# A change to a kernel

A Trainium2 kernel in raw Bass. Each change is traced through the code before it is run; then its result is given, and at the end why.

## The inputs

The reference program's inputs, by name, type and shape:

~~~text
x: float32 [8, 512, 256]
ctx_1024: float32 [8, 1024, 256]
mask_1x1xSxS2_bk1: bool [1, 1, 512, 1024]
L0_xattn_w_q: float32 [256, 1024]
L0_xattn_w_k: float32 [256, 1024]
L0_xattn_w_v: float32 [256, 1024]
L0_xattn_w_o: float32 [1024, 256]
L0_ffn_kernel: float32 [256, 256]
L0_ffn_bias: float32 [256]
L0_ffn_a: float32 [256, 16]
L0_ffn_b: float32 [16, 256]
~~~

## The kernel

This version passes the check below. Parts that the changes do not touch are left out, as marked.

~~~python
import concourse.bass as bass
from concourse import mybir
from contextlib import ExitStack
fp32 = mybir.dt.float32
fp16 = mybir.dt.float16
i32 = mybir.dt.int32
u8 = mybir.dt.uint8
ALU = mybir.AluOpType
ACT = mybir.ActivationFunctionType
AX = mybir.AxisListType
P = 128
EPS = 1e-5
QMAX = 7.0
ROUND = 1.5 * 2.0 ** 23
LOWEST = -3.0e38
MASKED = -1.0e30
WINDOW = 160
# ... lines 18 to 20 left out
def xattn_ffn(nc, x, ctx_in, mask, w_q, w_k, w_v, w_o, kern, bias, lora_a, lora_b, out):
    B, S, D = x.shape
    K = ctx_in.shape[1]
    HD = w_q.shape[1]
    DH = 64
    H = HD // DH
    R = lora_a.shape[1]
    ST, KT, DT, HT = S // P, K // P, D // P, HD // P
    NG = H // GROUP
    PV_BEHIND, HALF_BUFS, TURN_BUFS = 3, 3, 4
# ... lines 31 to 40 left out
    with es:
        def sb(name, shape, dt=fp32):
            return es.enter_context(nc.sbuf_tensor(name, shape, dt))
        def sem(name):
            return es.enter_context(nc.semaphore(name))
# ... lines 46 to 59 left out
        span = sb("span", [P, 20])
# ... lines 61 to 65 left out
        class Layout:
            def __init__(self):
                self.at = 0
            def take(self, shape, dt=fp32):
                n = 1
                for s in shape:
                    n *= s
                words = n if dt in (fp32, i32) else n // 2
                a = arena[:, self.at:self.at + words]
                self.at += words
                assert self.at * 4 <= ARENA, self.at * 4
                if dt != fp32:
                    a = a.bitcast(dt)
                names = [f"a{i}" for i in range(len(shape))]
                if len(shape) == 1:
                    return a
                return a.rearrange(f"p ({' '.join(names)}) -> p {' '.join(names)}",
                                   **{m: s for m, s in zip(names[1:], shape[1:])})
        g = Layout()
        wq = g.take([DT, HD])
        wk = g.take([DT, HD])
        wv = g.take([DT, HD])
        wo = g.take([HT, D])
        g_mask = g.take([ST, K])
# ... lines 90 to 92 left out
        g_xT = g.take([DT, S])
        g_cT = g.take([DT, K])
        g_qT = g.take([HT, S])
        g_kT = g.take([HT, K])
        g_v = g.take([KT, H, DH + 1])
        g_s = g.take([K])
        g_p = g.take([K])
        g_pT = g.take([KT, P])
        g_o = g.take([HD])
        g_oT = g.take([HT, P])
# ... lines 103 to 109 left out
        g_x1 = g.take([D])
        g_x1b = g.take([D])
        g_x2 = g.take([D])
        g_x2T = g.take([DT, P])
        g_y = g.take([2, D])
# ... lines 115 to 122 stand in the diff
        f_ffn_hi = f.take([DT, D], fp16)
        f_ffn_lo = f.take([DT, D], fp16)
        c_in = [f.take([D]) for _ in range(2)]
# ... lines 126 to 131 stand in the diff
        cT_lo = f.take([DT, WINDOW], fp16)
        rT_hi = f.take([DT, P], fp16)
        rT_lo = f.take([DT, P], fp16)
        f_k = [f.take([2, HT, WINDOW], fp16) for _ in range(2)]
        v_hi = [f.take([H, DH + 1], fp16) for _ in range(2)]
        v_lo = [f.take([H, DH + 1], fp16) for _ in range(2)]
        vr = [f.take([H, DH + 1], fp16) for _ in range(2)]
        vs_hi = f.take([H, DH + 1], fp16)
        vs_lo = f.take([H, DH + 1], fp16)
# ... lines 141 to 153 stand in the diff
        f_raw.at = f.at
        raw_w = [raw_q, raw_k, raw_v, f_raw.take([DT * HD])]
        attn = [f.take([HD]) for _ in range(2)]
        lora_at = Layout()
        lora_at.at = f.at
        lora = lora_at.take([DT, D])
        oT_hi = f.take([HT, P], fp16)
        oT_lo = f.take([HT, P], fp16)
# ... lines 162 to 164 left out
        x2T_hi = f.take([DT, P], fp16)
        x2T_lo = f.take([DT, P], fp16)
# ... lines 167 to 180 left out
        MIXED, FIRST, END, START, T0, T1, T2, SLOT, HEAD = 0, 1, 2, 3, 4, 5, 6, 8, 10
        KEEP, REST_KEEP, REST_ROW, LEAD = 11, 12, 13, 14
        ps_a = es.enter_context(nc.psum_tensor("ps_a", [P, 2, 1024], fp32))
        gp_s = ps_a
        ps_b = [es.enter_context(nc.psum_tensor(f"ps_b{i}", [P, 512], fp32)) for i in range(4)]
        gp_t = ps_b[0:2]
        gp_o, gp_w = ps_b[2], ps_b[3]
        p_scores = [ps_a[:, i, :].rearrange("p (i n) -> p i n", i=2) for i in range(2)]
        p_max = [p_scores[i][:, 0, 2 * WINDOW:2 * WINDOW + GROUP] for i in range(2)]
# ... lines 190 to 196 stand in the diff
        ffn_loaded = sem("ffn_loaded")
        mask_loaded = sem("mask_loaded")
        mask_cast = sem("mask_cast")
        counted = sem("counted")
        setup_dve = sem("setup_dve")
# ... lines 202 to 244 left out
        split_lo = [sem(f"split_lo{i}") for i in range(4)]
        scaled = sem("scaled")
# ... lines 247 to 258 left out
        item_made = sem("item_made")
        item_hi = sem("item_hi")
        item_done = sem("item_done")
# ... lines 262 to 278 left out
        ITEMS = []
        for d in range(DT):
            ITEMS.append(("xT", d, 0))
        for d in range(DT):
            for c in range(K // 512):
                ITEMS.append(("cT", d, c))
        for m in range(HT):
            ITEMS.append(("q", m, 0))
        for m in range(HT):
            for c in range(K // 512):
                ITEMS.append(("k", m, c))
        for t in range(KT):
            for c in range(HD // 512):
                ITEMS.append(("v", t, c))
        NI = len(ITEMS)
        assert NI % 2 == 0
        NU = ST * H
        TAIL = 5
        def item_evacuation(eng, kind, i, j, src, copy, scale_copy):
            if kind == "xT":
                return copy(g_xT[:, i, :], src[:, :])
            if kind == "cT":
                return copy(g_cT[:, i, j * 512:(j + 1) * 512], src[:, :])
            if kind == "q":
                return scale_copy(g_qT[:, i, :], src[:, :])
            if kind == "k":
# ... lines 305 to 311 left out
        LANES = 3
        QUADS = B // GROUP
        PROJ = [["c", "x0"], [], ["x1"], ["k0", "k1"],
                ["k2", "k3"], [], ["q0"], ["q1"],
                ["q2", "q3"], [], ["q4"], ["q5"],
                ["q6", "q7"], [], ["v0"], ["v1"]]
        QUAD_ITEMS = {5: "h", 7: "r0", 11: "r1"}
# ... lines 319 to 325 stand in the diff
            if k % (NS * GROUP) // NS == 2 and k < LAST - GROUP * NS and k % NS in QUAD_ITEMS:
                proj.append(QUAD_ITEMS[k % NS])
            late = [(name, k // NG - back) for name, back in LATE[k % NG] if 0 <= k // NG - back < NT]
            return proj, late
        items_at, hi_at = [len(ALL_PROJ)], [len(ALL_PROJ)]
        for k in range(SLOTS):
            proj, late = slot_items(k)
            assert len(proj) + len(late) <= LANES
            items_at.append(items_at[k] + len(proj) + len(late))
            hi_at.append(hi_at[k] + len(proj) + sum(name in SPLIT for name, _ in late))
        class Slot:
            def __init__(self, k):
                self.k = k
                self.u, self.batch, self.par = k % NS, k // NS, k // NS % 2
# ... lines 340 to 344 left out
            def bank(self, i):
                return (items_at[self.k] + i) % LANES
# ... lines 347 to 350 left out
        class Start:
            k, batch, par, proj = -1, -1, 1, ALL_PROJ
            def item(self, i, more=0):
                return i + more
            hi_item = item
            def bank(self, i):
                return i % LANES
        W_ORDER = (0, 1, 2, 3)
# ... lines 359 to 369 stand in the diff
                dve.wait_ge(ffn_steps, done)
            dve.wait_ge(ffn_max_all, 1)
            link(nc.vector.tensor_scalar(ffn_scale[:, 2:3], ffn_scale[:, 1:2], 1.0 / QMAX, None, ALU.mult), 1)
            link(nc.vector.reciprocal(ffn_scale[:, 3:4], ffn_scale[:, 2:3]), 2)
            link(nc.vector.tensor_scalar(ffn_t[:, :, :], ffn_w[:, :, :], ffn_scale[:, 3:4], ROUND, ALU.mult, ALU.add), 3)
        def ffn_weights(dve):
            def link(ins, done):
                ins.then_inc(ffn_steps, 1)
                dve.wait_ge(ffn_steps, done)
            link(nc.vector.tensor_scalar(ffn_w[:, :, :], ffn_t[:, :, :], ROUND, QMAX, ALU.subtract, ALU.min), 4)
            link(nc.vector.tensor_scalar(ffn_t[:, :, :], ffn_w[:, :, :], -8.0, ffn_scale[:, 2:3], ALU.max, ALU.mult), 5)
            dve.wait_ge(lora_copied, 1)
            nc.vector.tensor_tensor(ffn_w[:, :, :], ffn_t[:, :, :], lora, ALU.add).then_inc(ffn_made, 1)
        def rest_ready(batch):
            quad = batch // GROUP
            if quad == 0:
                return ALL_PROJ.index("h") + 1
            k = (quad * GROUP - 2) * NS + next(u for u in QUAD_ITEMS if QUAD_ITEMS[u] == "h")
            return items_at[k] + slot_items(k)[0].index("h") + 1
        def values_ready(batch):
            quad = batch // GROUP
            if quad == 0:
                return ALL_PROJ.index("r1") + 1
            k = (quad * GROUP - 2) * NS + next(u for u in QUAD_ITEMS if QUAD_ITEMS[u] == "r1")
            return items_at[k] + slot_items(k)[0].index("r1") + 1
        def fast_sp(sp):
# ... lines 396 to 402 left out
            def rest_values(batch):
                sp.wait_ge(item_done, values_ready(batch))
                if batch >= 2:
                    sp.wait_ge(pv_made, (batch - 1) * NS)
                rows = slice(REST * (batch % GROUP), REST * (batch % GROUP + 1))
                for i, src in enumerate((vs_hi, vs_lo, vs_hi)):
                    sp.dma_start(vr[batch % 2][REST * i:REST * (i + 1)], src[rows]).then_inc(vr_loaded[batch % 2], 16)
            def slot(s):
# ... lines 411 to 415 left out
                if s.u == 4 and s.batch + 1 < B:
                    rest_values(s.batch + 1)
                if s.u == 1 and s.norm_ahead:
                    sp.wait_ge(xn_made, ST * (s.batch + 2))
                    sp.dma_start(x_in, x_v[s.batch + 2]).then_inc(x_loaded, 16)
# ... lines 421 to 443 left out
        def fast_pool(pool):
            def norm(n):
# ... lines 446 to 448 left out
                nc.gpsimd.tensor_tensor(ln_shift, ln_minus, ln_rstd, ALU.mult).then_inc(ln_rstd_made, 1)
            def rest_parts(i):
                return p_half[i][:, 2].rearrange("p e (c k) -> p e c k", c=P // REST)
            def split_probs(k):
# ... lines 453 to 456 left out
                main, rest = probs[k % 2][:, :, 0:P], probs[k % 2][:, :, P:WINDOW]
# ... lines 458 to 460 left out
                nc.gpsimd.tensor_copy(rests[:, :, 0:2, :], rest.unsqueeze(2).broadcast_to([P, GROUP, 2, REST])) \
                    .then_inc(p_hi_made, 1)
                pool.wait_ge(p_hi_made, 2 * k + 1)
                nc.gpsimd.tensor_tensor(lo_main, main, hi_main, ALU.subtract)
# ... lines 465 to 470 stand in the diff
            split_probs(0)
            split_low(nc.gpsimd, 3)
            norm(2)
            def slot(s):
# ... lines 475 to 477 left out
                if s.g == 2 and 0 <= tile < NT:
# ... lines 479 to 481 left out
                    nc.gpsimd.tensor_tensor(t_shift, t_minus, t_rstd, ALU.mult).then_inc(t_rstd_made, 1)
                    nc.gpsimd.tensor_tensor(x1b[tile % 2], x1, bias_all[:, :], ALU.add).then_inc(x1b_made, 1)
                if s.u == 1 and s.norm_ahead:
                    pool.wait_ge(item_made, ALL_PROJ.index("c") + 1 if s.batch == 0 else items_at[s.k - 1 - NS] + 1)
                    gather(s.batch + 2)
                if s.u == 2 and s.batch % GROUP == 1 and s.batch < B - GROUP:
                    pool.wait_ge(item_made, rest_ready(s.batch))
                    gather_rest(s.batch // GROUP + 1)
                if s.u == 11 and s.norm_ahead:
                    norm(s.batch + 3)
            for k in range(SLOTS):
                slot(Slot(k))
        def high(act, i):
            act.wait_ge(raw_loaded[i], 16)
            nc.scalar.activation(w_hi[i], raw_w[i], ACT.Copy, scale=WS).then_inc(split_hi, 1)
        def rescale(act, i):
            act.wait_ge(split_hi, W_ORDER.index(i) + 1)
            nc.scalar.activation(raw_w[i], raw_w[i], ACT.Copy, scale=WS).then_inc(scaled, 1)
        def fast_act(act):
            def item(s, i, name):
                par = 1 - s.par
                kind, j = name[0], int(name[1:] or 0)
                act.wait_ge(item_made, s.item(i, 1))
                bank = p_item[s.bank(i)]
                if kind == "c":
                    own = slice(REST * ((s.batch + 1) % GROUP), REST * ((s.batch + 1) % GROUP + 1))
                    ins = nc.scalar.activation(cT_hi[:, :, 0:P], bank[:, 0:D].rearrange("p (d k) -> p d k", d=DT),
                                               ACT.Copy)
                    act.wait_ge(item_done, rest_ready(s.batch + 1))
                    nc.scalar.activation(cT_hi[:, :, P:WINDOW], rT_hi[:, :, own], ACT.Copy)
                    ins = nc.scalar.activation(cT_lo[:, :, P:WINDOW], rT_lo[:, :, own], ACT.Copy)
                elif kind == "h":
                    ins = nc.scalar.activation(rT_hi, bank[:, 0:D].rearrange("p (d k) -> p d k", d=DT), ACT.Copy)
                elif kind == "x":
                    ins = nc.scalar.activation(xT_hi[:, j, :], bank[:, :], ACT.Copy)
# ... lines 517 to 521 left out
                elif kind == "v":
                    n = H // 2
                    ins = nc.scalar.activation(v_hi[par][:, n * j:n * (j + 1), 0:DH],
                                               bank[:, :].rearrange("p (h d) -> p h d", h=n), ACT.Copy,
                                               scale=span[:, KEEP:KEEP + 1])
                elif kind == "r":
                    n = H // 2
                    if s.k >= 0:
                        for i in range(2):
                            act.wait_ge(vr_loaded[i], 16 * 3 * ((s.batch + 2) // 2))
                    ins = nc.scalar.activation(vs_hi[:, n * j:n * (j + 1), 0:DH],
                                               bank[:, :].rearrange("p (h d) -> p h d", h=n), ACT.Copy,
                                               scale=span[:, REST_KEEP:REST_KEEP + 1])
                else:
                    ins = nc.scalar.activation(f_q[par][:, 0, j, :], bank[:, :], ACT.Copy)
                ins.then_inc(item_hi, 1)
# ... lines 538 to 546 left out
            def norm_apply(t, n):
                act.wait_ge(ln_rstd_made, n)
                nc.scalar.activation(xn[:, t, :], x_in[:, t, :], ACT.Identity, bias=ln_shift[:, t:t + 1],
                                     scale=ln_rstd[:, t:t + 1]).then_inc(xn_made, 1)
            def tail_item(s, i, name):
                act.wait_ge(item_made, s.item(i, 1))
                bank = p_item[s.bank(i)]
# ... lines 554 to 558 left out
                ins.then_inc(item_hi, 1)
# ... lines 560 to 574 left out
            def slot(s):
# ... lines 576 to 582 left out
                if s.k == 4:
                    act.wait_ge(ffn_made, 1)
                    nc.scalar.activation(f_ffn_hi, ffn_w[:, :, :], ACT.Copy).then_inc(split_hi, 1)
# ... lines 586 to 594 left out
        def fast_dve(dve):
            links = [0]
            def link(ins):
                links[0] += 1
                ins.then_inc(f_chain, 1)
                dve.wait_ge(f_chain, links[0])
            start = Start()
            dve.sem_inc(out_stored[0], 16)
            dve.sem_inc(out_stored[1], 16)
# ... lines 604 to 608 left out
            def norm_var():
# ... lines 610 to 614 left out
                nc.vector.tensor_scalar(ln_var, ln_mv[:, :, 1], EPS, None, ALU.add).then_inc(ln_var_made, 1)
            def item(s, i, name):
                par = 1 - s.par
                kind, j = name[0], int(name[1:] or 0)
                dve.wait_ge(item_hi, s.hi_item(i, 1))
                bank = p_item[s.bank(i)]
# ... lines 621 to 649 left out
                ins.then_inc(item_done, 1)
            def maxima(k):
# ... lines 652 to 656 left out
                nc.vector.tensor_scalar(neg_max[k % 2], p_max[k % 2], F_EXP, None, ALU.mult).then_inc(max_made, 1)
            for i, name in enumerate(ALL_PROJ):
# ... lines 659 to 665 left out
                if name == "v0":
# ... lines 667 to 671 left out
                    nc.vector.tensor_scalar(vs_hi[:, :, DH], ones_h[:, 0:H], span[:, REST_KEEP:REST_KEEP + 1], None,
                                            ALU.mult).then_inc(keep_made, 1)
# ... lines 674 to 677 left out
            def tail_item(s, i, name, tile):
                bank = p_item[s.bank(i)]
                if name in SPLIT:
                    split_before = sum(other in SPLIT for other, _ in s.late[:i - len(s.proj)])
                    dve.wait_ge(item_hi, s.hi_item(len(s.proj) + split_before, 1))
                else:
                    dve.wait_ge(item_made, s.item(i, 1))
                if name[0] == "o":
                    m = slice(HT // 2 * int(name[1]), HT // 2 * (int(name[1]) + 1))
                    nc.vector.tensor_tensor(oT_lo[:, m, :].rearrange("p t q -> p (t q)"), bank[:, :],
                                            oT_hi[:, m, :].rearrange("p t q -> p (t q)"), ALU.subtract) \
                        .then_inc(item_done, 1)
                elif name == "n":
                    nc.vector.tensor_tensor(x2T_lo.rearrange("p t q -> p (t q)"), bank[:, 0:D],
                                            x2T_hi.rearrange("p t q -> p (t q)"), ALU.subtract).then_inc(item_done, 1)
                elif name == "w":
# ... lines 694 to 696 left out
                    nc.vector.scalar_tensor_tensor(out=x1, in0=bank[:, 0:D], scalar=1.0 / (WS * WS),
                                                   in1=x_res[:, tile % 2], op0=ALU.mult, op1=ALU.add) \
                        .then_inc(item_done, 1)
                    dve.wait_ge(item_done, s.item(i, 1))
# ... lines 701 to 703 left out
                    nc.vector.tensor_scalar(t_minus, t_mv[:, 0:1], -1.0, None, ALU.mult)
                    nc.vector.tensor_scalar(t_var, t_mv[:, 1:2], EPS, None, ALU.add).then_inc(t_var_made, 1)
                else:
                    dve.wait_ge(x1b_made, tile + 1)
                    dve.wait_ge(out_stored[tile % 2], 16 * (tile // 2 + 1))
                    nc.vector.tensor_tensor(y[:, tile % 2], bank[:, 0:D], x1b[tile % 2], ALU.add).then_inc(out_made, 1)
                    dve.wait_ge(out_made, tile + 1)
                    dve.sem_inc(item_done, 1)
            def slot(s):
                k = s.k - PV_BEHIND - 1
                if 0 <= k < LAST:
# ... lines 715 to 717 left out
                    nc.vector.tensor_tensor(
                        attn[k // NG % 2][:, k % NG * GROUP * DH:(k % NG + 1) * GROUP * DH]
                        .rearrange("p (h d) -> p h d", h=GROUP),
                        out_bank[:, :, 0:DH], inv_sum[k % 2].unsqueeze(2).broadcast_to([P, GROUP, DH]), ALU.mult) \
# ... lines 722 to 724 left out
                if b:
                    for i, name in enumerate(b.proj[:first]):
# ... lines 727 to 733 left out
                if s.k == 5:
                    dve.wait_ge(split_hi, 5)
                    nc.vector.tensor_tensor(f_ffn_lo, ffn_w[:, :, :], f_ffn_hi, ALU.subtract).then_inc(ffn_split, 1)
                if b:
                    for i, name in enumerate(b.proj[first:]):
                        item(b, first + i, name)
                    for i, (name, tile) in enumerate(b.late):
                        tail_item(b, len(b.proj) + i, name, tile)
                if s.norm_ahead and s.u in (9, 10):
                    for t in range(ST // 2 * (s.u - 9), ST // 2 * (s.u - 8)):
                        norm_stats(t, 16 * (s.batch + 3))
                if s.norm_ahead and s.u == 11:
# ... lines 746 to 751 stand in the diff
            def halves(dst, terms, first=True, last=True):
                n = 3 * len(terms)
                for j, (a_hi, a_lo, b_hi, b_lo) in enumerate(terms):
                    for i, (a, c) in enumerate(((a_hi, b_hi), (a_hi, b_lo), (a_lo, b_hi))):
                        at = 3 * j + i
                        mm = nc.tensor.matmul(dst, a, c, start=(first and at == 0), stop=(last and at == n - 1))
                return mm
            def claim(s, i):
                if s.k >= 0 or i >= LANES:
                    pe.wait_ge(item_done, s.item(i, 1 - LANES))
                return p_item[s.bank(i)]
            def item(s, i, name):
                kind, j = name[0], int(name[1:] or 0)
                bank = claim(s, i)
                if kind == "c":
                    b = s.batch + 1
                    pe.wait_ge(gathered[b % 2], 16 * (b // 2 + 1))
                    for d in range(DT):
                        mm = nc.tensor.transpose(bank[:, d * P:(d + 1) * P], c_in[b % 2][:, d * P:(d + 1) * P],
                                                 ident[:, :])
                elif kind == "h":
                    pe.wait_ge(rest_gathered, 16 * ((s.batch + 2) // GROUP + 1))
                    for d in range(DT):
                        mm = nc.tensor.transpose(bank[:, d * P:(d + 1) * P], c_rest[:, d * P:(d + 1) * P], ident[:, :])
                elif kind == "x":
                    pe.wait_ge(xn_made, ST * (s.batch + 2))
                    for t in range(ST):
                        mm = nc.tensor.transpose(bank[:, t * P:(t + 1) * P], xn[:, t, j * P:(j + 1) * P], ident[:, :])
                elif kind == "k":
                    a, z = K_TILES * j, K_TILES * (j + 1)
                    for m in range(a, z):
                        cols = slice(m * P, (m + 1) * P)
# ... lines 784 to 790 stand in the diff
                else:
                    high, low = (cT_hi, cT_lo) if kind == "v" else (rT_hi, rT_lo)
                    cols = slice(j * 512, (j + 1) * 512)
                    mm = halves(bank[:, :], [(high[:, d, 0:P], low[:, d, 0:P], wt(2, 0)[:, d, cols],
                                              wt(2, 1)[:, d, cols]) for d in range(DT)])
                mm.then_inc(item_made, 1)
            def queries_done(batch, grp):
                last = f"q{2 * grp + 1}"
                if batch == 0:
                    return max(ALL_PROJ.index(last), ALL_PROJ.index(f"k{grp}")) + 1
                u = next(u for u in range(NS) if last in PROJ[u])
                return Slot((batch - 1) * NS + u).item(PROJ[u].index(last), 1)
            def scores(k):
                par, t, grp = k // NS % 2, k % NS // NG, k % NG
                if t == 0:
                    pe.wait_ge(item_done, queries_done(k // NS, grp))
                if k >= 2:
# ... lines 808 to 814 stand in the diff
                    for q_half, k_half in ((0, 0), (0, 1), (1, 0)):
                        for e in range(2):
                            own = slice(e * DH, (e + 1) * DH)
                            mm = nc.tensor.matmul(p_scores[k % 2][:, e, i * WINDOW:(i + 1) * WINDOW],
                                                  f_q[par][own, q_half, m, t * P:(t + 1) * P],
# ... lines 820 to 822 left out
            def weighted_values(k):
# ... lines 824 to 831 left out
                turn, cols = pT[k % TURN_BUFS], DH + 1
                for e in range(GROUP):
                    h, dst = grp * GROUP + e, p_out[:, e * cols:(e + 1) * cols]
# ... lines 835 to 839 left out
            for i, name in enumerate(ALL_PROJ):
                if i < len(AHEAD):
                    continue
                if name in ("k0", "v0"):
                    pe.wait_ge(split_lo[{"k0": 1, "v0": 2}[name]], 1)
                if name == "k0":
                    pe.wait_ge(item_done, ALL_PROJ.index("c") + 1)
                item(start, i, name)
                if name == "k1":
                    scores(0)
                if name == "k2":
                    scores(1)
            pe.wait_ge(keep_made, 1)
            def tail_item(s, i, name, tile):
                bank = claim(s, i)
                if name[0] == "o":
                    pe.wait_ge(attn_made, NG * tile + (2 if name == "o0" else 4))
                    for m in range(HT // 2):
                        c = int(name[1]) * HT // 2 + m
                        mm = nc.tensor.transpose(bank[:, m * P:(m + 1) * P],
                                                 attn[tile % 2][:, c * P:(c + 1) * P], ident[:, :])
                elif name == "w":
                    if tile == 0:
                        pe.wait_ge(split_lo[3], 1)
                    pe.wait_ge(item_done, items_at[s.k - 1])
                    mm = halves(bank[:, 0:D], [(oT_hi[:, m, :], oT_lo[:, m, :], wt(3, 0)[:, m, :],
                                                wt(3, 1)[:, m, :]) for m in range(HT)])
                elif name == "n":
                    pe.wait_ge(x2_made, tile + 1)
                    for d in range(DT):
                        mm = nc.tensor.transpose(bank[:, d * P:(d + 1) * P], x2[:, d * P:(d + 1) * P], ident[:, :])
                else:
                    if tile == 0:
                        pe.wait_ge(ffn_split, 1)
                    pe.wait_ge(item_done, items_at[s.k - 1])
                    mm = halves(bank[:, 0:D], [(x2T_hi[:, d, :], x2T_lo[:, d, :], f_ffn_hi[:, d, :],
                                                f_ffn_lo[:, d, :]) for d in range(DT)])
                mm.then_inc(item_made, 1)
            def slot(s):
# ... lines 879 to 882 left out
                for i, name in enumerate(s.proj):
                    item(s, i, name)
                for i, (name, tile) in enumerate(s.late):
                    tail_item(s, len(s.proj) + i, name, tile)
            for k in range(SLOTS):
                slot(Slot(k))
        def after_setup(eng):
            for i in range(4):
# ... lines 891 to 897 stand in the diff
            eng.wait_ge(item_hi, len(AHEAD))
            eng.wait_ge(lora_copied, 1)
            eng.wait_ge(bias_copied, 1)
            eng.wait_ge(ffn_made, 1)
            eng.wait_ge(xn_made, ST)
# ... lines 903 to 915 left out
        def general_pool(pool):
            after_setup(pool)
            nc.gpsimd.memset(g_v[:, :, :, DH:DH + 1], 1.0).then_inc(g_ones, 1)
            with pool.Fori(0, B) as b:
                pool.wait_ge(g_var, b * (ST + 1) + 1)
                nc.gpsimd.tensor_tensor(rstd[:, :], var_eps[:, :], neg_half[:, :], ALU.pow).then_inc(g_rstd, 1)
                for t in range(ST):
# ... lines 923 to 926 left out
                    nc.gpsimd.tensor_tensor(g_x1b[:, :], g_x1[:, :], bias_all[:, :], ALU.add).then_inc(g_x1b_made, 1)
        def general_act(act):
            after_setup(act)
            act.sem_inc(y_stored[0], 16)
            act.sem_inc(y_stored[1], 16)
            with act.Fori(0, B) as b:
                for n in range(1, NI, 2):
                    kind, i, j = ITEMS[n]
                    act.wait_ge(g_item_made, b * NI + (n + 1))
                    item_evacuation(act, kind, i, j, gp_t[1],
                                    lambda o, s: nc.scalar.activation(o, s, ACT.Copy),
                                    lambda o, s: nc.scalar.activation(o, s, ACT.Copy, scale=SCALE)) \
                        .then_inc(g_item_act, 1)
                for u in range(NU):
# ... lines 941 to 944 left out
                    nc.scalar.activation(g_pT[:, KT // 2:KT, :].rearrange("p t q -> p (t q)"), gp_t[1][:, :],
                                         ACT.Copy).then_inc(g_pT_act, 1)
        def general_dve(dve):
# ... lines 948 to 953 left out
            nc.vector.tensor_scalar(g_mask, g_mask, MASKED, None, ALU.mult).then_inc(g_setup, 1)
# ... lines 955 to 957 left out
            nc.vector.tensor_scalar(g_nan, g_nan, MASKED, 0.0, ALU.mult, ALU.mult).then_inc(g_setup, 1)
            dve.wait_ge(g_setup, 4)
            LINKS = ST + 1 + NU + ST * 2
            with dve.Fori(0, B) as b:
                chain[0] = 0
                base = b * LINKS
                def link(ins, apart=False):
                    chain[0] += 1
                    ins.then_inc(g_dve, 1)
                    dve.wait_ge(g_dve, base + chain[0])
                    if apart:
                        nc.vector.memset(wait_slot[:, :], 0.0)
# ... lines 970 to 976 left out
                nc.vector.tensor_scalar(var_eps[:, :], mean_var[:, :, 1], EPS, None, ALU.add).then_inc(g_var, 1)
                dve.wait_ge(g_rstd, b * (ST + 1) + 1)
                for t in range(ST):
                    nc.vector.tensor_scalar(g_xn[:, t, :], g_x[:, t, :], mean_var[:, t, 0:1], rstd[:, t:t + 1],
                                            ALU.subtract, ALU.mult).then_inc(g_xn_made, 1)
                for n in range(0, NI, 2):
                    kind, i, j = ITEMS[n]
# ... lines 984 to 987 left out
                def mask_scores(u):
# ... lines 989 to 995 left out
                    nc.vector.tensor_scalar(g_max[:, 1:2], g_max[:, 0:1], -1.0, None, ALU.mult).then_inc(g_masked, 1)
                def norm_heads(u):
# ... lines 998 to 1002 left out
                    nc.vector.tensor_scalar(g_o[:, h * DH:(h + 1) * DH], gp_o[:, 0:DH], g_inv[:, :],
                                            g_nan[:, u // H:u // H + 1], ALU.mult, ALU.add).then_inc(g_o_made, 1)
                mask_scores(0)
                for u in range(NU):
# ... lines 1007 to 1012 left out
                    if u % H == H - 1:
# ... lines 1014 to 1028 left out
                        nc.vector.tensor_scalar(g_x2[:, :], g_x1[:, :], mean_var[:, 0, 0:1], rstd[:, 0:1],
                                                ALU.subtract, ALU.mult).then_inc(g_x2_made, 1)
# ... lines 1031 to 1039 left out
        def general_pe(pe):
# ... lines 1041 to 1043 left out
            pe.sem_inc(g_item_dve, 1)
            pe.sem_inc(g_item_act, 1)
            pe.sem_inc(g_probs, 1)
            pe.sem_inc(g_masked, 1)
            pe.sem_inc(y_made, 1)
            pe.sem_inc(g_probsT, 1)
            pe.sem_inc(g_o_made, 1)
            with pe.Fori(0, B) as b:
# ... lines 1052 to 1092 left out
                for u in range(NU):
# ... lines 1094 to 1108 left out
                    if u % H == H - 1:
# ... lines 1110 to 1122 left out
                        for m in range(HT):
                            mm = nc.tensor.matmul(gp_w[:, 0:D], g_oT[:, m, :], wo[:, m, :], start=(m == 0),
                                                  stop=(m == HT - 1))
# ... lines 1126 to 1137 left out
        def path(eng, fast, general):
            eng.wait_ge(setup_done, 1)
            with eng.If(eng.value_load(flag[0:1, 0:1], min_val=0, max_val=1)):
                fast(eng)
            with eng.Else():
                general(eng)
        @block.sync
        def _(sp):
            sp.dma_start(mask_u8[:, :, :], mask_v).then_inc(mask_loaded, 16)
            sp.dma_start(x_in, x_v[0]).then_inc(x_loaded, 16)
            for i in W_ORDER:
                sp.dma_start(raw_w[i].rearrange("p (t n) -> p t n", t=HT if i == 3 else DT),
# ... lines 1150 to 1154 left out
        def _(pool):
# ... lines 1156 to 1162 left out
            nc.gpsimd.iota(key_no, pattern=[[1, K]], base=0, channel_multiplier=0,
                           allow_small_or_imprecise_dtypes=True).then_inc(consts_made, 1)
            nc.gpsimd.iota(key_left, pattern=[[-1, K]], base=K, channel_multiplier=0,
                           allow_small_or_imprecise_dtypes=True).then_inc(consts_made, 1)
            nc.gpsimd.iota(batch_row[:, :, :], pattern=[[K, B], [0, 2]], base=0, channel_multiplier=0,
                           allow_small_or_imprecise_dtypes=True).then_inc(consts_made, 1)
            nc.gpsimd.iota(span[:, SLOT:SLOT + 1], pattern=[[0, 1]], base=0, channel_multiplier=1,
                           allow_small_or_imprecise_dtypes=True).then_inc(consts_made, 1)
# ... lines 1171 to 1178 stand in the diff
            gather_rest(0)
            split_low(nc.gpsimd, 1)
            path(pool, fast_pool, general_pool)
        @block.scalar
        def _(act):
# ... lines 1184 to 1188 left out
            for t in range(ST - 1, ST):
                nc.scalar.activation(mask_h[:, t, :], mask_u8[:, t, :], ACT.Copy).then_inc(mask_cast, 1)
            def query_high(j):
                i = ALL_PROJ.index(f"q{j}")
                act.wait_ge(item_made, i + 1)
                nc.scalar.activation(f_q[0][:, 0, j, :], p_item[i % LANES][:, :], ACT.Copy).then_inc(item_hi, 1)
            high(act, 0)
            act.wait_ge(aT_made, 1)
            nc.scalar.activation(aT[:, :], p_bias[0:R, 0:D], ACT.Copy).then_inc(aT_copied, 1)
# ... lines 1198 to 1214 stand in the diff
            query_high(5)
            path(act, fast_act, general_act)
        @block.vector
        def _(dve):
            steps = [0]
            def link(ins):
                steps[0] += 1
                ins.then_inc(setup_dve, 1)
                dve.wait_ge(setup_dve, steps[0])
# ... lines 1224 to 1233 left out
            nc.vector.tensor_scalar(ln_var, ln_mv[:, :, 1], EPS, None, ALU.add).then_inc(ln_var_made, 1)
            def col(i):
                return span[:, i:i + 1]
            dve.wait_ge(ffn_loaded, 64)
            nc.vector.tensor_reduce(ffn_scale[:, 0:1], ffn_w[:, :, :].rearrange("p t n -> p (t n)"), AX.X, ALU.max,
                                    apply_absolute_value=True).then_inc(ffn_max_part, 1)
            dve.wait_ge(consts_made, 7)
            link(nc.vector.tensor_scalar(col(T0), col(SLOT), 1.0 / REST, -0.5 * (REST - 1) / REST, ALU.mult,
# ... lines 1242 to 1256 stand in the diff
                nc.vector.tensor_tensor(f_q[0][:, 1, j, :], p_item[i % LANES][:, :], f_q[0][:, 0, j, :],
# ... lines 1258 to 1300 stand in the diff
            dve.wait_ge(ffn_max_spread, 1)
            nc.vector.tensor_copy(ffn_scale[:, 1:2], p_max_all).then_inc(ffn_max_all, 1)
            path(dve, fast_dve, general_dve)
        @block.tensor
        def _(pe):
            pe.wait_ge(consts_made, 7)
            pe.wait_ge(mask_cast, ST)
            for c in range(K // 512):
                for t in range(ST):
                    mm = nc.tensor.matmul(ps_a[:, 0, c * 512:(c + 1) * 512], ones_h[:, :],
# ... lines 1311 to 1318 left out
            for j in range(DT):
                for t in range(ST):
                    mm = nc.tensor.transpose(p_item[j][:, t * P:(t + 1) * P], xn[:, t, j * P:(j + 1) * P], ident[:, :])
                mm.then_inc(item_made, 1)
            pe.wait_ge(aT_copied, 1)
            for d in range(DT):
                mm = nc.tensor.matmul(p_lora[:, d * D:(d + 1) * D], aT[:, d * P:(d + 1) * P], b_sb[:, :],
                                      start=True, stop=True)
# ... lines 1327 to 1345 stand in the diff
            for j in range(1, 4):
                query(j)
            pe.wait_ge(ffn_max_row, 1)
            nc.tensor.matmul(p_max_all, ones_row[:, :], ffn_scale[0:1, 1:2], start=True, stop=True) \
                .then_inc(ffn_max_spread, 1)
# ... lines 1351 to 1356 left out
def kernel(**inputs):
# ... lines 1358 to 1363 left out
    for name in _INS:
        a = _np.ascontiguousarray(inputs[name])
        arrays[f"in_{name}_dram"] = a
        args.append(nc.dram_tensor(f"in_{name}_dram", a.shape, _mybir.dt.from_np(a.dtype), kind="ExternalInput").ap())
    for i, (shape, dtype) in enumerate(_OUTS):
        dt = _mybir.dt.from_np(_np.dtype(dtype))
        args.append(nc.dram_tensor(f"out_{i}_dram", shape, dt, kind="ExternalOutput").ap())
# ... lines 1371 to 1374 left out
~~~

## The check

Each version is built for the chip and then run in the instruction-level simulator with its race detector on. The run must end, and the outputs must be finite and agree with the reference within bounds. A version can fail by a data race, a semaphore race, a deadlock, NaN or inf, wrong values, a read of memory that it has not written, or a refusal by the build. The simulator fills memory that was never written with NaN and refuses most reads of bytes that still belong to an earlier tile.

## Change 1, to the kernel above

~~~diff
--- before.py
+++ after.py
@@ -115,8 +115,7 @@
         f = Layout()
         f_q = [f.take([2, HT, S], fp16) for _ in range(2)]
         f_raw = Layout()
-        f_raw.at = f.at // 4
-        raw_q = f_raw.take([DT * HD])
+        f_raw.at = f.at // 2
         raw_k, raw_v = f_raw.take([DT * HD]), f_raw.take([DT * HD])
         w_hi = [f.take([DT * HD], fp16) for _ in range(4)]
         w_lo = [f.take([DT * HD], fp16) for _ in range(4)]
@@ -126,6 +125,9 @@
         c_rest = f.take([D])
         x_in = f.take([ST, D])
         xn = f.take([ST, D])
+        xT_at = Layout()
+        xT_at.at = f.at
+        xT_first = xT_at.take([DT, S])
         xT_hi = f.take([DT, S], fp16)
         xT_lo = f.take([DT, S], fp16)
         cT_hi = f.take([DT, WINDOW], fp16)
@@ -141,13 +143,14 @@
         an = Layout()
         an.at = f.at
         mask_h = an.take([ST, K], fp16)
-        penalty = an.take([K], fp16)
         key_no = an.take([K], fp16)
         key_left = an.take([K], fp16)
-        counts = an.take([K], fp16)
         scratch = an.take([K], fp16)
         probs = [f.take([GROUP, WINDOW]) for _ in range(2)]
         p_half = [f.take([3, GROUP, P], fp16) for _ in range(HALF_BUFS)]
+        assert an.at <= f.at
+        f_raw.at = f.at
+        raw_q = f_raw.take([DT * HD])
         pT = [f.take([3, GROUP, P], fp16) for _ in range(TURN_BUFS)]
         neg_max = [f.take([GROUP]) for _ in range(2)]
         inv_sum = [f.take([GROUP]) for _ in range(2)]
@@ -190,7 +193,7 @@
         p_out = ps_b[0]
         p_lora, p_bias = ps_b[0], ps_a[:, 1, 512:1024]
         p_item = ps_b[1:4]
-        p_max_row, p_max_all = ps_a[0:1, 0, 0:P], ps_a[:, 0, 512:513]
+        p_max_row, p_max_all = ps_a[0:1, 1, 0:P], ps_a[:, 1, 256:257]
         ident_made = sem("ident_made")
         consts_made = sem("consts_made")
         w_loaded = sem("w_loaded")
@@ -319,7 +322,7 @@
         LATE = [[("n", 3)], [("w", 2)], [("f", 3), ("o0", 1)], [("o1", 1)]]
         K_TILES = 2
         AHEAD = ["x0", "x1"] + [f"q{i}" for i in range(6)]
-        ALL_PROJ = AHEAD + ["h", "c", "q6", "k0", "k1", "q7", "k2", "k3", "v0", "v1", "r0", "r1"]
+        ALL_PROJ = AHEAD + ["h", "c", "q6", "k0", "q7", "k1", "k2", "k3", "v0", "v1", "r0", "r1"]
         SPLIT = ("o0", "o1", "n")
         def slot_items(k):
             proj = list(PROJ[k % NS]) if k < LAST - NS else []
@@ -359,11 +362,6 @@
         def split_low(eng, i):
             eng.wait_ge(scaled, W_ORDER.index(i) + 1)
             eng.tensor_tensor(w_lo[i], raw_w[i], w_hi[i], ALU.subtract).then_inc(split_lo[i], 1)
-        def split_low_part(eng, i, part):
-            def cols(w):
-                return w.rearrange("p (t n) -> p t n", t=DT)[:, :, part * HD // 2:(part + 1) * HD // 2]
-            eng.wait_ge(scaled, W_ORDER.index(i) + 1)
-            eng.tensor_tensor(cols(w_lo[i]), cols(raw_w[i]), cols(w_hi[i]), ALU.subtract).then_inc(split_lo[i], 1)
         def ffn_grid(dve):
             def link(ins, done):
                 ins.then_inc(ffn_steps, 1)
@@ -465,6 +463,7 @@
                 pool.wait_ge(p_hi_made, 2 * k + 2)
                 nc.gpsimd.tensor_tensor(rests[:, :, 2, :], rest, rests[:, :, 0, :], ALU.subtract).then_inc(p_lo_made, 1)
             split_low(nc.gpsimd, 2)
+            split_low(nc.gpsimd, 0)
             gather(1)
             for i in range(HALF_BUFS):
                 nc.gpsimd.memset(rest_parts(i)[:, :, 3, :], 0.0)
@@ -746,6 +745,12 @@
                     norm_var()
             for k in range(SLOTS):
                 slot(Slot(k))
+        def first_query(j, bank):
+            w = raw_w[0].rearrange("p (t n) -> p t n", t=DT)
+            for d in range(DT):
+                mm = nc.tensor.matmul(bank[:, :], w[:, d, j * P:(j + 1) * P], xT_first[:, d, :], start=(d == 0),
+                                      stop=(d == DT - 1))
+            return mm
         def fast_pe(pe):
             def wt(i, half):
                 return (w_hi, w_lo)[half][i].rearrange("p (t n) -> p t n", t=HT if i == 3 else DT)
@@ -784,7 +789,11 @@
                         mm = halves(bank[:, (m - a) * WINDOW:(m - a + 1) * WINDOW],
                                     [(wt(1, 0)[:, d, cols], wt(1, 1)[:, d, cols], cT_hi[:, d, :],
                                       cT_lo[:, d, :]) for d in range(DT)])
+                elif kind == "q" and s.k < 0:
+                    mm = first_query(j, bank)
                 elif kind == "q":
+                    if s.batch == 0 and j == 0:
+                        pe.wait_ge(split_lo[0], 1)
                     cols = slice(j * P, (j + 1) * P)
                     mm = halves(bank[:, :], [(wt(0, 0)[:, d, cols], wt(0, 1)[:, d, cols], xT_hi[:, d, :],
                                               xT_lo[:, d, :]) for d in range(DT)])
@@ -808,7 +817,6 @@
                     pe.wait_ge(exp_made, k - 1)
                 elif k == 1:
                     pe.wait_ge(bias_copied, 1)
-                else:
                     pe.wait_ge(ffn_max_all, 1)
                 for i in range(2):
                     m = 2 * grp + i
@@ -891,7 +899,6 @@
                 eng.wait_ge(raw_loaded[i], 16)
             eng.wait_ge(x_loaded, 32)
             eng.wait_ge(scaled, 3)
-            eng.wait_ge(split_lo[0], 2)
             eng.wait_ge(split_lo[1], 1)
             eng.wait_ge(gathered[0], 16)
             eng.wait_ge(rest_gathered, 16)
@@ -1171,8 +1178,6 @@
             pool.wait_ge(consts_made, 7)
             pool.wait_ge(ln_var_made, 1)
             nc.gpsimd.tensor_tensor(ln_rstd, ln_var, neg_half[:, :], ALU.pow).then_inc(ln_rstd_made, 1)
-            split_low_part(nc.gpsimd, 0, 0)
-            split_low_part(nc.gpsimd, 0, 1)
             pool.wait_ge(rows_made, 1)
             gather(0)
             pool.wait_ge(rows_made, 2)
@@ -1198,17 +1203,17 @@
             rescale(act, 0)
             for j in range(DT):
                 act.wait_ge(item_made, j + 1)
-                nc.scalar.activation(xT_hi[:, j, :], p_item[j][:, :], ACT.Copy).then_inc(item_hi, 1)
+                nc.scalar.activation(xT_first[:, j, :], p_item[j][:, :], ACT.Copy).then_inc(item_hi, 1)
             high(act, 1)
+            query_high(0)
             rescale(act, 1)
-            query_high(0)
+            query_high(1)
+            high(act, 2)
+            query_high(2)
+            rescale(act, 2)
+            query_high(3)
             act.wait_ge(bias_made, 1)
             nc.scalar.activation(bias_all[:, :], p_bias[:, 0:D], ACT.Copy).then_inc(bias_copied, 1)
-            query_high(1)
-            query_high(2)
-            high(act, 2)
-            query_high(3)
-            rescale(act, 2)
             act.wait_ge(lora_made, 1)
             nc.scalar.activation(lora.rearrange("p t n -> p (t n)"), p_lora[:, :], ACT.Copy).then_inc(lora_copied, 1)
             query_high(4)
@@ -1242,15 +1247,12 @@
                                          ALU.add))
             link(nc.vector.tensor_scalar(col(HEAD), col(T0), ROUND, ROUND, ALU.add, ALU.subtract))
             link(nc.vector.tensor_scalar(col(T0), col(HEAD), -float(REST), col(SLOT), ALU.mult, ALU.add))
-            nc.vector.tensor_scalar(col(SLOT + 1), col(T0), float(P), None, ALU.add)
+            link(nc.vector.tensor_scalar(key_left, key_left, -0.125, None, ALU.mult))
+            link(nc.vector.tensor_scalar(col(SLOT + 1), col(T0), float(P), None, ALU.add))
             dve.wait_ge(ln_rstd_made, 1)
             for t in range(ST):
                 nc.vector.tensor_scalar(xn[:, t, :], x_in[:, t, :], ln_mv[:, t, 0:1], ln_rstd[:, t:t + 1],
                                         ALU.subtract, ALU.mult).then_inc(xn_made, 1)
-            def input_low(j):
-                dve.wait_ge(item_hi, j + 1)
-                nc.vector.tensor_tensor(xT_lo[:, j, :], p_item[j][:, :], xT_hi[:, j, :], ALU.subtract) \
-                    .then_inc(item_done, 1)
             def query_low(j):
                 i = ALL_PROJ.index(f"q{j}")
                 dve.wait_ge(item_hi, i + 1)
@@ -1258,43 +1260,42 @@
                                         ALU.subtract).then_inc(item_done, 1)
             def row_numbers(j):
                 link(nc.vector.tensor_scalar(scratch, key_no, col(SLOT + j), None, ALU.is_equal))
-                link(nc.vector.tensor_tensor_reduce(out=scratch, in0=scratch, in1=counts, scale=1.0, scalar=0.0,
-                                                    op0=ALU.mult, op1=ALU.add, accum_out=col(KEEP + j)))
+                link(nc.vector.tensor_tensor_reduce(out=scratch, in0=ps_a[:, 0, :], in1=scratch, scale=1.0, scalar=0.0,
+                                                    op0=ALU.mult, op1=ALU.add, accum_out=col(T2)))
+                link(nc.vector.tensor_scalar(col(KEEP + j), col(T2), S - 0.5, None, ALU.is_lt))
                 link(nc.vector.tensor_scalar(col(T0), col(SLOT + j), col(FIRST), col(KEEP + j), ALU.subtract,
                                              ALU.mult))
                 link(nc.vector.tensor_tensor(col(T1), col(T0), col(FIRST), ALU.add))
             dve.wait_ge(counted, 1)
-            link(nc.vector.tensor_scalar(penalty, ps_a[:, 0, :], -8.0, None, ALU.mult))
-            link(nc.vector.tensor_tensor_reduce(out=scratch, in0=penalty, in1=key_left, scale=1.0, scalar=LOWEST,
-                                                op0=ALU.add, op1=ALU.max, accum_out=col(FIRST)))
-            link(nc.vector.tensor_scalar(col(FIRST), col(FIRST), -1.0, float(K), ALU.mult, ALU.add))
-            link(nc.vector.tensor_copy(col(LEAD), col(FIRST)))
-            link(nc.vector.tensor_scalar(col(FIRST), col(FIRST), float(K - 1), 0.0, ALU.min, ALU.max))
+            link(nc.vector.tensor_tensor_reduce(out=scratch, in0=ps_a[:, 0, :], in1=key_left, scale=1.0, scalar=-LOWEST,
+                                                op0=ALU.add, op1=ALU.min, accum_out=col(T0)))
+            link(nc.vector.tensor_scalar(col(LEAD), col(T0), 8.0, float(K), ALU.mult, ALU.add))
+            link(nc.vector.tensor_scalar(col(FIRST), col(LEAD), float(K - 1), 0.0, ALU.min, ALU.max))
             link(nc.vector.tensor_scalar(col(START), col(FIRST), float(K - WINDOW), None, ALU.min))
             link(nc.vector.tensor_scalar(span[:, SLOT:SLOT + 2], span[:, SLOT:SLOT + 2], col(START), None, ALU.add))
-            link(nc.vector.tensor_scalar(counts, penalty, -8.0 * (S - 0.5), None, ALU.is_gt))
-            for j in range(DT):
-                input_low(j)
             row_numbers(0)
             nc.vector.tensor_scalar(key_rows[:, :, 0], batch_row[:, :, 0], col(T1), None, ALU.add).then_inc(rows_made, 1)
-            dve.wait_ge(split_lo[0], 2)
+            dve.wait_ge(item_hi, DT)
+            dve.sem_inc(item_done, DT)
             query_low(0)
             row_numbers(1)
             link(nc.vector.tensor_scalar(col(REST_ROW), col(HEAD), float(K), col(T1), ALU.mult, ALU.add))
             nc.vector.tensor_scalar(key_rows[:, 0:QUADS, 1], batch_row[:, 0:B:GROUP, 1], col(REST_ROW), None,
                                     ALU.add).then_inc(rows_made, 1)
             query_low(1)
+            link(nc.vector.tensor_scalar(key_no, key_no, -0.125, None, ALU.mult))
+            link(nc.vector.tensor_tensor_reduce(out=scratch, in0=ps_a[:, 0, :], in1=key_no, scale=1.0, scalar=-LOWEST,
+                                                op0=ALU.add, op1=ALU.min, accum_out=col(END)))
             query_low(2)
-            link(nc.vector.tensor_tensor_reduce(out=scratch, in0=penalty, in1=key_no, scale=1.0, scalar=LOWEST,
-                                                op0=ALU.add, op1=ALU.max, accum_out=col(END)))
-            query_low(3)
-            link(nc.vector.tensor_scalar(penalty, penalty, -4.0, None, ALU.is_lt))
-            link(nc.vector.tensor_tensor_reduce(out=scratch, in0=penalty, in1=counts, scale=1.0, scalar=0.0,
+            link(nc.vector.tensor_scalar(scratch, ps_a[:, 0, :], S - 0.5, None, ALU.is_lt))
+            link(nc.vector.tensor_tensor_reduce(out=scratch, in0=ps_a[:, 0, :], in1=scratch, scale=1.0, scalar=0.0,
                                                 op0=ALU.mult, op1=ALU.add, accum_out=col(MIXED)))
-            link(nc.vector.tensor_scalar(col(T0), col(END), col(LEAD), float(WINDOW) - 0.5, ALU.subtract, ALU.is_lt))
-            link(nc.vector.tensor_scalar(col(T1), col(LEAD), float(K) - 0.5, col(T0), ALU.is_lt, ALU.mult))
+            link(nc.vector.tensor_scalar(col(T0), col(END), -8.0, col(LEAD), ALU.mult, ALU.subtract))
+            link(nc.vector.tensor_scalar(col(T1), col(LEAD), float(K) - 0.5, None, ALU.is_lt))
+            link(nc.vector.tensor_scalar(col(T1), col(T0), float(WINDOW) - 0.5, col(T1), ALU.is_lt, ALU.mult))
             link(nc.vector.tensor_scalar(col(T2), col(MIXED), 0.5, col(T1), ALU.is_lt, ALU.mult))
             link(nc.vector.tensor_copy(flag[:, :], col(T2)))
+            query_low(3)
             dve.sem_inc(setup_done, 1)
             dve.wait_ge(ffn_max_turned, 1)
             nc.vector.tensor_reduce(ffn_scale[0:1, 1:2], p_max_row, AX.X, ALU.max).then_inc(ffn_max_row, 1)
@@ -1327,19 +1328,13 @@
             mm.then_inc(lora_made, 1)
             nc.tensor.matmul(p_bias[:, 0:D], ones_row[:, :], bias_row[:, :], start=True, stop=True) \
                 .then_inc(bias_made, 1)
-            w_q_hi, w_q_lo = (w[0].rearrange("p (t n) -> p t n", t=DT) for w in (w_hi, w_lo))
             def query(j):
                 i = ALL_PROJ.index(f"q{j}")
                 if i >= LANES:
                     pe.wait_ge(item_done, max(i + 1 - LANES, DT))
-                pe.wait_ge(split_lo[0], 1 + j // (HT // 2))
-                cols = slice(j * P, (j + 1) * P)
-                for d in range(DT):
-                    for n, (w, x_half) in enumerate(((w_q_hi, xT_hi), (w_q_hi, xT_lo), (w_q_lo, xT_hi))):
-                        mm = nc.tensor.matmul(p_item[i % LANES][:, :], w[:, d, cols], x_half[:, d, :],
-                                              start=(d == 0 and n == 0), stop=(d == DT - 1 and n == 2))
-                mm.then_inc(item_made, 1)
-            pe.wait_ge(item_done, DT)
+                first_query(j, p_item[i % LANES]).then_inc(item_made, 1)
+            pe.wait_ge(item_hi, DT)
+            pe.wait_ge(scaled, 1)
             query(0)
             pe.wait_ge(ffn_max_part, 1)
             nc.tensor.transpose(p_max_row, ffn_scale[:, 0:1], ident[:, :]).then_inc(ffn_max_turned, 1)
~~~

### Trace

1. Hunks in order.
 - Layout: `raw_q` leaves `f_raw.at = f.at // 4` and goes behind `p_half`; `raw_k` and `raw_v` start at `f.at // 2`.
 - `xT_first`, fp32 `[DT, S]`, is laid over `xT_hi` and `xT_lo`.
 - `penalty` and `counts` are gone, and `assert an.at <= f.at` is new.
 - `p_max_row` and `p_max_all` move to `ps_a[:, 1, ...]`.
 - `ALL_PROJ`: `q7` now precedes `k1`.
 - `split_low_part` is removed; fast Pool gains `split_low(nc.gpsimd, 0)`.
 - `first_query` is new, used for start items `q*`. A later `q0` waits for `split_lo[0]`.
 - `scores`: the `ffn_max_all` wait moves from k = 0 to k = 1.
 - `after_setup` drops the `split_lo[0]` wait.
 - ACT setup writes `xT_first` and is reordered.
 - DVE setup: span arithmetic is redone on `ps_a[:, 0, :]`, and `input_low` becomes `dve.sem_inc(item_done, DT)`.
 - PE setup: `query` uses fp32 operands and waits `item_hi`, `scaled`.

2. Sizes. `p_lora` holds DT*D columns in one 512-column bank and `q0..q7` gives HT = 8, so DT = 2, D = 256, HD = 1024, H = 16. GROUP = 4 and NG = 4. `PROJ` has 16 slots, so ST = 4 and S = 512. K is 1024, as `ps_a[:, 0, :]` holds it.

3. Does the new assert hold? `an`: `mask_h` 4*1024 fp16 = 2048 words, then three fp16 rows of 512 words, total 3584. `f`: `probs` 2*4*160 = 1280, `p_half` 3*(3*4*128/2 = 768) = 2304, total 3584. 3584 <= 3584 is true, and `raw_q` begins exactly behind `scratch`.

4. What lies under `raw_q` (2048 words)? `pT` is 4*768 = 3072 words, so only `pT[0]`, `pT[1]` and part of `pT[2]` are shared; `neg_max` and `raw_w[3]` (taken at the later `f.at`) lie beyond. `f.at` after `f_q` is 8192, so `raw_k` is 4096..6143 and `raw_v` 6144..8191, as before. `f_q[0]` now covers no raw weights. Arena size does not grow, because `xT_at` is an alias.

5. Can `pT` be written while `raw_q` is still read? The readers are PE `query(0..5)`, `first_query` for `q6` and `q7`, ACT `high`/`rescale`, and Pool `split_low(nc.gpsimd, 0)`. The writer of `pT` is in left-out lines. It needs turned data from `p_half[0]`, which Pool makes in `split_probs(0)` after the exponentials of `scores(0)`. New order: index 10 `q6`, 11 `k0`, 12 `q7`, 13 `k1`, then `if name == "k1": scores(0)`. Matmuls complete in program order, so `q7` is finished before `scores(0)` is. Pool runs `split_low(2)`, `split_low(0)`, `gather(1)`, the memsets, then `split_probs(0)`, whose `p_hi_made`/`p_lo_made` increments come after on the same queue. The printed order covers both readers.

6. `xT_first` against `xT_hi`: 1024 words against 512 + 512, an exact cover. The first write of `xT_hi` in the fast path is slot 0's `x0`, where ACT waits `item_made` for an item made after `q7`. DVE's `xT_lo` follows `item_hi`. Both come after the last reader of `xT_first`.

7. First read of `xT_first` and of the scaled weights: PE waits `item_hi, DT` (both ACT writes) and `scaled, 1` (the in-place rescale of `raw_w[0]`). WS scales both `w_hi` and `raw_w`, so the query has the same factor. Both operands are fp32, 128 stationary columns, 512 moving, one bank: legal. `start=(d == 0)` opens each group, and no other group shares the bank.

8. Lanes. `query(0)` is i = 2, lane 2, unused. `query(1)` is i = 3, lane 0, waits `item_done` >= 2; DVE raises it by 2 only after `dve.wait_ge(item_hi, DT)`, so ACT has read lanes 0 and 1. `query(2)` lane 1 waits 2. `query(3)` lane 2 waits 3, which is `query_low(0)`. A middle one, `query(4)`, waits 4, which is `query_low(1)`. In the setup all `item_done` increments come from DVE, the `sem_inc` ahead of the `query_low` ones, so no level is ambiguous here.

9. Is there a cycle? ACT: two `xT_first` copies, `high(1)`, `query_high(0)`, `rescale(1)`, `query_high(1)`, `high(2)`, `query_high(2)`, `rescale(2)`, `query_high(3)`, bias. `item_hi` steps 1..6 match `query_low`'s i+1. PE makes bias before `query(0)`. `query(3)` needs `query_low(0)`, which needs `item_hi` 3 and the rows chain, not bias. Pool needs `rows_made` and `scaled` 2, and DVE waits for Pool only through `ln_rstd_made`, issued earlier. DVE's `query_low(3)` precedes `setup_done`; `ffn_max_row` follows it; PE asks for that after `query(3)`. No cycle in the printed lines.

10. `w_lo[0]` loses its early producer. Its first reader is now batch 1's `q0`, in slot 6 with `s.batch == 0`, which waits `split_lo[0], 1`; later readers follow on PE. The removed function incremented twice; the remaining waits printed ask for 1. The general path never reads `w_lo`, and its PE reads of `raw_w[0]` are ended by `item_hi, len(AHEAD)`.

11. PSUM. `ps_a[:, 0, :]` keeps the counts until DVE's last read, before `setup_done`; `scores(0)` runs behind `path`. `p_max_row` (columns 0..127) and `p_max_all` (256) share one bank of `ps_a[:, 1]`, separate from `p_bias` at 512. The matmul waits `ffn_max_row`, so the row was read. `scores(1)` writes both banks after `bias_copied` and `ffn_max_all`. Each DVE operation has one PSUM input.

12. Arithmetic, with c the count. `key_left` = -(K-k)/8, multiples of 0.125 down to -128: exact in fp16. T0 = min(c-(K-k)/8), LEAD = 8*T0+K = K-max(K-k-8c), the old value. All masked: T0 = 384, LEAD = 4096, so T1 = 0. END = min(c-k/8); -8*END-LEAD is the old END-LEAD. `key_no` is scaled only after `row_numbers(1)`, its last unscaled use. Rows: one-hot times c sums to c, `S - 0.5` `is_lt` gives the old keep bit; the slots stay within START+159 <= 1023. MIXED sums c where c < 511.5, nonzero exactly when a mixed key exists, and the test is `< 0.5`. The initial value 3e38 is right for a minimum.

13. Same-engine hazards on DVE: T0 is overwritten by the reduce, and its reader, the `SLOT + 1` line, now carries a `link`. T2, KEEP and LEAD writes are linked before use. `scratch` sits under `p_half[2]`, whose Pool memset follows `setup_done`; all scratch uses are linked before that.

14. Weighing. No fault follows from the printed lines. The riskiest new access is `raw_w[0]` read by `q7` and by Pool under `pT`; the `q7`-before-`k1` order with `scores(0)` after `k1`, and `split_low(nc.gpsimd, 0)` ahead of `split_probs(0)`, close it. The residue is the left-out writer of `pT` and any left-out user of `penalty` or `counts`. The forecast is a pass.

Verdict before the run: it passes the check (chance of passing: 87 in 100).

### Result

The version passed the check. It also gave the right result on a Trainium2 chip.

## Why change 1 passed

A near version failed with a data race:

~~~text
RaceCondition: Single-core race (core 0)
WRITE(span) without proper synchronization with prior op READ(span) which is DVE instruction #18, but this WRITE is only synchronized with DVE instructions through #17.
Prior Instruction I-4089 : DVE TensorScalarPtr wait:S[setup_dve]>=6 out=[dt.float32@span_set+9:[[20, 128], [1, 1]]] in=[dt.float32@span_set+4:[[20, 128], [1, 1]], 128] op0=AluOpType.add reverse0=False op1=AluOpType.bypass reverse1=False apply_transpose=False is_tensor_scalar_addr=False is_scalar_tensor_tensor=False is_tensor_tensor_scan=False negate_second_output=False 
[cut]
~~~

From that version to this one:

~~~diff
--- before.py
+++ after.py
@@ -194,5 +194,5 @@
         p_lora, p_bias = ps_b[0], ps_a[:, 1, 512:1024]
         p_item = ps_b[1:4]
-        p_max_row, p_max_all = ps_a[0:1, 0, 0:P], ps_a[:, 0, 512:513]
+        p_max_row, p_max_all = ps_a[0:1, 1, 0:P], ps_a[:, 1, 256:257]
         ident_made = sem("ident_made")
         consts_made = sem("consts_made")
@@ -818,5 +818,4 @@
                 elif k == 1:
                     pe.wait_ge(bias_copied, 1)
-                else:
                     pe.wait_ge(ffn_max_all, 1)
                 for i in range(2):
@@ -1250,5 +1249,5 @@
             link(nc.vector.tensor_scalar(col(T0), col(HEAD), -float(REST), col(SLOT), ALU.mult, ALU.add))
             link(nc.vector.tensor_scalar(key_left, key_left, -0.125, None, ALU.mult))
-            nc.vector.tensor_scalar(col(SLOT + 1), col(T0), float(P), None, ALU.add)
+            link(nc.vector.tensor_scalar(col(SLOT + 1), col(T0), float(P), None, ALU.add))
             dve.wait_ge(ln_rstd_made, 1)
             for t in range(ST):
~~~

The easiest break is the reuse of `col(T0)`. The line writing `col(SLOT + 1)` reads T0. After it come only the `ln_rstd_made` wait, the `xn` writes (DVE does not wait for them here) and `dve.wait_ge(counted, 1)`. The first new reduce then writes T0 through `accum_out=col(T0)`. Neither wait reports that the earlier DVE read has finished. The `link(...)` around the `SLOT + 1` line does: it increments `setup_dve`, and DVE waits for that count.

The near version had that line bare. Its message names I-4089: output at `span_set+9` (`SLOT + 1`), input at `span_set+4` (T0), with a later WRITE(span) ordered only through DVE instruction #17 while the read is #18. The message does not print the writer; the T0 reduce is the likely one.

The kernel before the change also left the line bare. There, a linked `penalty` operation that wrote no `span` came first after `counted`, and T0 was rewritten only in `row_numbers(0)`, several linked steps later.

The deciding rule behind the message: a VectorE overwrite of what an earlier VectorE instruction reads needs a wait or an explicit drain covering that read, even on one engine. The Trainium skill's VectorE page measures a missing wait only for read-after-write; harm from this write-after-read on a chip is not run.

The trace in hindsight. The forecast was right, and step 13 decided it: T0 "is overwritten by the reduce", and its reader "now carries a `link`". One clause is false: step 9 says DVE waits for Pool "only through `ln_rstd_made`", but DVE also runs `dve.wait_ge(consts_made, 7)`, which Pool's `iota` lines raise; Pool issues those before `ln_rstd_made`, so the finding of no cycle stands. The recount agrees: 3584 words on both sides of the assert, `pT` 3072 against `raw_q` 2048, all-masked LEAD 8*384 + 1024 = 4096, and highest row 864 + 159 = 1023. Step 14 ranked the `raw_w[0]` overlap above the T0 reuse, though the near version failed on `span`. Step 5 leaned on the left-out writer of `pT`, step 8 on the left-out call of `query(4)`, and step 10 on general-path lines only partly printed. The pass settles, for the checked run, the doubts over the `pT` writer and over leftover users of `penalty` or `counts`.

To carry over. When a change removes or reorders linked VectorE operations, or gives a result a reused scratch column, find the last unlinked reader of that column and check that a completion wait covering it still stands before the new write.
